# A change to a kernel

A Trainium2 kernel in Tile for eight cores. Each change is traced through the code before it is run; then its result is given, and at the end why.

## The inputs

From the reference program:

~~~python
kernel_name = 'mk_seq_preln_d1_jaxref_r8_b5619e'
_drawn_inputs = setup_float32
def setup_float32(seed: int=0):
    np.random.seed(seed)
    _w = jnp.asarray
    def _L0_attn_setup():
        import jax, jax.numpy as jnp
        import numpy as np
        NUM_HEADS = 16
        key = jax.random.key(0)
        ks = jax.random.split(key, 9)
        B, S, D = (2, 256, 256)
        scale = 1.0 / np.sqrt(D).astype(np.float32)
        x = jax.random.normal(ks[0], (B, S, D), jnp.float32)
        wq = jax.random.normal(ks[1], (D, D), jnp.float32) * scale
        wk = jax.random.normal(ks[2], (D, D), jnp.float32) * scale
        wv = jax.random.normal(ks[3], (D, D), jnp.float32) * scale
        wo = jax.random.normal(ks[4], (D, D), jnp.float32) * scale
        bq = jax.random.normal(ks[5], (D,), jnp.float32) * 0.02
        bk = jax.random.normal(ks[6], (D,), jnp.float32) * 0.02
        bv = jax.random.normal(ks[7], (D,), jnp.float32) * 0.02
        bo = jax.random.normal(ks[8], (D,), jnp.float32) * 0.02
        return {'x': x, 'wq': wq, 'bq': bq, 'wk': wk, 'bk': bk, 'wv': wv, 'bv': bv, 'wo': wo, 'bo': bo}
    _L0_attn_in = _L0_attn_setup()
    def _L0_ffn_setup():
        import jax, jax.numpy as jnp
        import numpy as np
        NUM_EXPERTS = 64
        TOP_K = 8
        HIDDEN = 256
        INTER = 128
        key = jax.random.key(0)
        k1, k2, k3, k4 = jax.random.split(key, 4)
        scale = 1.0 / np.sqrt(HIDDEN)
        hidden_states = jax.random.normal(k1, (4, 256, HIDDEN), dtype=jnp.float32)
        gate_w = jax.random.normal(k2, (NUM_EXPERTS, HIDDEN), dtype=jnp.float32) * scale
        w13 = jax.random.normal(k3, (NUM_EXPERTS, 2 * INTER, HIDDEN), dtype=jnp.float32) * scale
        w2 = jax.random.normal(k4, (NUM_EXPERTS, HIDDEN, INTER), dtype=jnp.float32) * (1.0 / np.sqrt(INTER))
        return {'hidden_states': hidden_states, 'gate_w': gate_w, 'w13': w13, 'w2': w2}
    _L0_ffn_in = _L0_ffn_setup()
    _d = {'L0_attn_x': _L0_attn_in['x'], 'L0_attn_wq': _L0_attn_in['wq'], 'L0_attn_bq': _L0_attn_in['bq'], 'L0_attn_wk': _L0_attn_in['wk'], 'L0_attn_bk': _L0_attn_in['bk'], 'L0_attn_wv': _L0_attn_in['wv'], 'L0_attn_bv': _L0_attn_in['bv'], 'L0_attn_wo': _L0_attn_in['wo'], 'L0_attn_bo': _L0_attn_in['bo'], 'L0_ffn_gate_w': _L0_ffn_in['gate_w'], 'L0_ffn_w13': _L0_ffn_in['w13'], 'L0_ffn_w2': _L0_ffn_in['w2']}
    _x0 = _d['L0_attn_x']
    _d['L0_attn_x'] = jax.random.normal(jax.random.fold_in(jax.random.key(0), 1), (8, 256, 256), dtype=_x0.dtype)
    del _x0
    return _d
def setup_float32(seed=0):
    import zlib
    import numpy as np
    out = dict(_drawn_inputs(seed))
    spreads = {}
    factors = {'L0_attn_bq': 8.0, 'L0_attn_bk': 8.0, 'L0_attn_bv': 2.694, 'L0_attn_bo': 2.777}
    for name, (base, spread) in spreads.items():
        noise = np.random.default_rng([zlib.crc32(name.encode()), seed]).standard_normal(out[name].shape)
        drawn = base * np.exp(spread * noise) if base else spread * noise
        out[name] = jnp.asarray(drawn.astype(out[name].dtype))
    for name, factor in factors.items():
        out[name] = (out[name] * factor).astype(out[name].dtype)
    return out
def setup_inputs():
    return {k: jnp.asarray(v).astype(jnp.bfloat16) for k, v in setup_float32(0).items()}
~~~

## The kernel

This version passes the check below.

~~~python
import concourse.bass as bass
import concourse.tile as tile
from concourse import mybir
from concourse.masks import make_identity
from contextlib import ExitStack
ALL = ("core_a", "core_b", "hbm")
GROUPS = [list(range(8))]
BF = mybir.dt.bfloat16
F32 = mybir.dt.float32
I32 = mybir.dt.int32
AF = mybir.ActivationFunctionType
OP = mybir.AluOpType
AX = mybir.AxisListType
ENG = {mybir.EngineType.PE, mybir.EngineType.Activation, mybir.EngineType.DVE}
CAP = 32
OVT = 32
KOV = 3
def input_shard_spec():
    return {"L0_attn_x": (ALL, None, None)}
def kernel(tc: tile.TileContext, ins: dict, outs: list) -> None:
    nc = tc.nc
    out = outs[0]
    x_d = ins["L0_attn_x"]
    w13_d = ins["L0_ffn_w13"].ap()
    w2_d = ins["L0_ffn_w2"].ap()
    with ExitStack() as es:
        one = es.enter_context(tc.sbuf_pool(name="one", bufs=1))
        work = es.enter_context(tc.sbuf_pool(name="work", bufs=2))
        hp = es.enter_context(tc.sbuf_pool(name="hp", bufs=8))
        psum = es.enter_context(tc.psum_pool(name="psum", bufs=2))
        def pb_(name, dt=F32, tag="b", bufs=5):
            return psum.tile([128, 512 if dt == F32 else 1024], dt, name=name, tag=tag, bufs=bufs)
        def pl_(name, dt=F32):
            return pb_(name, dt, "l", 2)
        def T(shape, dt, name):
            return one.tile(shape, dt, name=name)
        def vcopy(o, i):
            nc.vector.tensor_copy(o, i)
        def acopy(o, i):
            nc.scalar.copy(out=o, in_=i)
        nc.scalar.preload_act_table_set("natural_log_exp_and_others")
        x_sb = T([128, 2, 256], BF, "x_sb")
        wqk = T([128, 2, 2, 256], BF, "wqk")
        wvo = T([128, 2, 2, 256], BF, "wvo")
        brow = T([1, 4, 256], BF, "brow")
        gw = T([64, 256], BF, "gw")
        w13 = T([128, 8, 2, 256], BF, "w13")
        w2 = T([128, 8, 2, 128], BF, "w2")
        wload = lambda n: ins["L0_attn_" + n].ap().rearrange("(t p) d -> p t d", p=128)
        nc.sync.dma_start(out=x_sb[:], in_=x_d[0].rearrange("(t p) d -> p t d", p=128))
        nc.scalar.dma_start(out=wqk[:, 0], in_=wload("wq"))
        pid = nc.sync.partition_id()
        nc.scalar.dma_start(out=wqk[:, 1], in_=wload("wk"))
        for i, n in enumerate(("bq", "bk")):
            nc.scalar.dma_start(out=brow[:, i], in_=ins["L0_attn_" + n][:].unsqueeze(0))
        nc.sync.dma_start(out=wvo[:, 0], in_=wload("wv"))
        for h in range(2):
            nc.sync.dma_start(out=w13[:, 4 * h:4 * h + 4],
                              in_=w13_d[bass.ds(pid * 8 + 4 * h, 4)].rearrange("e (g p) h -> p e g h", p=128))
        nc.sync.dma_start(out=wvo[:, 1], in_=wload("wo"))
        nc.sync.dma_start(out=w2[:], in_=w2_d[bass.ds(pid * 8, 8)].rearrange("e (p t) i -> p e t i", t=2))
        eps = T([128, 1], F32, "eps")
        nc.gpsimd.memset(eps[:], 1e-5)
        ident = T([128, 128], BF, "ident")
        make_identity(nc, ident[:])
        wqkT = T([128, 2, 2, 16, 32], BF, "wqkT")
        bpad = T([1, 2, 16, 32], BF, "bpad")
        ones = T([128, 128], BF, "ones")
        nc.gpsimd.memset(ones[:], 1.0)
        wz = T([128, 512], BF, "wz")
        nc.vector.memset(wz[:], 0.0)
        nc.vector.memset(wqkT[:], 0.0)
        nc.vector.memset(bpad[:], 0.0)
        cmask = T([128, 128], BF, "cmask")
        nc.gpsimd.affine_select(out=cmask[:], in_=ones[:], compare_op=OP.is_ge, fill=0.0, base=0,
                                pattern=[[1, 128]], channel_multiplier=-1)
        vaug = T([128, 2, 16, 17], BF, "vaug")
        for i, n in ((2, "bv"), (3, "bo")):
            nc.gpsimd.dma_start(out=brow[:, i], in_=ins["L0_attn_" + n][:].unsqueeze(0))
        nc.gpsimd.dma_start(out=gw[:], in_=ins["L0_ffn_gate_w"][:, :])
        nc.gpsimd.memset(vaug[:, :, :, 16:17], 1.0)
        iota1 = T([128, 32], BF, "iota1")
        nc.gpsimd.iota(iota1[:], pattern=[[1, 32]], base=1, channel_multiplier=0, allow_small_or_imprecise_dtypes=True)
        iota4 = T([128, 32, 4], BF, "iota4")
        nc.gpsimd.iota(iota4[:], pattern=[[1, 32], [0, 4]], base=1, channel_multiplier=0, allow_small_or_imprecise_dtypes=True)
        revp = T([1, 64], F32, "revp")
        nc.gpsimd.iota(revp[:], pattern=[[1, 64]], base=1, channel_multiplier=0, allow_small_or_imprecise_dtypes=True)
        xn = T([128, 2, 256], BF, "xn")
        xnT = T([128, 2, 256], BF, "xnT")
        wvoT = T([128, 2, 2, 256], BF, "wvoT")
        bcol = T([128, 8], F32, "bcol")
        qkT = T([128, 2, 4, 256], BF, "qkT")
        pT = T([128, 16, 384], BF, "pT")
        x1 = T([128, 2, 256], F32, "x1")
        xn2 = T([128, 2, 256], BF, "xn2")
        xn2T = T([128, 2, 256], BF, "xn2T")
        gwT = T([128, 2, 64], BF, "gwT")
        w13T = T([128, 2, 8, 256], BF, "w13T")
        w2T = T([128, 8, 256], BF, "w2T")
        attn = T([128, 2, 256], BF, "attn")
        attnT = T([128, 2, 256], BF, "attnT")
        def tps(ps, srcs, width=128):
            for i, s in enumerate(srcs):
                nc.tensor.transpose(ps[: s.shape[1], width * i:width * i + s.shape[0]], s,
                                    ident[: s.shape[0], : s.shape[0]])
        def quad(src):
            return [src[:, t, 128 * k:128 * k + 128] for k in range(2) for t in range(2)]
        def transpose_act(src, dst, engs):
            for t in range(2):
                ps = pb_("tp", BF)
                tps(ps, [src[:, t, 128 * k:128 * k + 128] for k in range(2)])
                engs[t](dst[:, :, 128 * t:128 * t + 128], ps[:, 0:256].rearrange("p (k c) -> p k c", k=2))
        heater = psum.tile([128, 512], F32, name="heater", tag="h", bufs=1)
        def heat(n):
            for i in range(n):
                nc.tensor.matmul(heater[:], lhsT=wz[:, 0:128], rhs=wz[:], start=True, stop=True)
        def ln_bn(st, x, t):
            nc.vector.bn_stats(out=st[:, t], in_=x[:, t, :])
        def ln_new():
            return work.tile([128, 2, 6], F32, name="st", tag="st")
        def ln_stats(st, nmr=None):
            mv = work.tile([128, 2, 2], F32, name="mv", tag="mv")
            rs = work.tile([128, 2], F32, name="rs", tag="rs")
            for t in range(2):
                nc.vector.bn_aggr(out=mv[:, t], in_=st[:, t])
            if nmr is not None:
                nc.gpsimd.tensor_scalar(nmr[:], mv[:, 1, 0:1], -1.0, None, op0=OP.mult)
            nc.scalar.activation(rs[:], mv[:, :, 1], AF.Ln, bias=eps[:])
            nc.scalar.activation(rs[:], rs[:], AF.Exp, scale=-0.5)
            return mv, rs
        def ln_apply(x, o, mv, rs):
            for t in range(2):
                nc.vector.tensor_scalar(o[:, t, :], x[:, t, :], mv[:, t, 0:1], rs[:, t:t + 1], op0=OP.subtract, op1=OP.mult)
        def bias_cols():
            pb = pb_("pb")
            for i in range(8):
                nc.tensor.matmul(pb[:, i:i + 1],
                                 lhsT=bpad[:, i // 4, 4 * (i % 4):4 * (i % 4) + 4, :].rearrange("p h d -> p (h d)"),
                                 rhs=ones[0:1, 0:1], start=True, stop=True)
            vcopy(bcol[:], pb[:, 0:8])
        def proj(g):
            pq = [pl_("pq"), pl_("pk")]
            for w in range(2):
                for k in range(2):
                    nc.tensor.matmul(pq[w][:, 0:256],
                                     lhsT=wqkT[:, w, k, 4 * g:4 * g + 4, :].rearrange("p h d -> p (h d)"),
                                     rhs=xnT[:, k], start=(k == 0), stop=(k == 1))
            nc.vector.tensor_scalar(qkT[:, 0, g], pq[0][:, 0:256], bcol[:, g:g + 1], None, op0=OP.add)
            if g == 0:
                nc.scalar.activation(qkT[:, 1, g], pq[1][:, 0:256], AF.Identity, bias=bcol[:, 4 + g:5 + g])
            else:
                nc.vector.tensor_scalar(qkT[:, 1, g], pq[1][:, 0:256], bcol[:, 4 + g:5 + g], None, op0=OP.add)
        def wvo_prep(w, eng):
            ps = pb_("tpv", BF)
            tps(ps, quad(wvo[:, w]))
            eng(wvoT[:, w].rearrange("p k c -> p (k c)"), ps[:, 0:512])
        def vproj(t):
            pv = pb_("pv")
            nc.tensor.matmul(pv[:, 0:256], lhsT=ones[0:1, :], rhs=brow[:, 2], start=True, stop=False)
            for k in range(2):
                nc.tensor.matmul(pv[:, 0:256], lhsT=xnT[:, k, 128 * t:128 * t + 128], rhs=wvoT[:, 0, k], start=False, stop=(k == 1))
            vcopy(vaug[:, t, :, 0:16], pv[:, 0:256].rearrange("p (h d) -> p h d", d=16))
        w13b = [(e, g, k) for e in range(8) for k in range(2) for g in range(2)]
        def wprep_t(i):
            ps = pb_("tpw", BF)
            if i < 4:
                tps(ps, [w13[:, e, g, 128 * k:128 * k + 128] for e, g, k in w13b[8 * i:8 * i + 8]])
            elif i < 6:
                tps(ps, [w2[:, e, t] for e in range(4 * i - 16, 4 * i - 12) for t in range(2)])
            else:
                tps(ps, [gw[:, 128 * k:128 * k + 128] for k in range(2)], width=64)
            return ps
        def wprep_e(i, ps, eng):
            if i < 4:
                eng(w13T[:, :, 2 * i:2 * i + 2, :].rearrange("p k e c -> p e k c"),
                    ps[:].rearrange("p (e k c) -> p e k c", e=2, k=2))
            elif i < 6:
                eng(w2T[:, 4 * i - 16:4 * i - 12, :].rearrange("p e c -> p (e c)"), ps[:])
            else:
                eng(gwT[:].rearrange("p k c -> p (k c)"), ps[:, 0:128])
        def wprep(i, eng):
            wprep_e(i, wprep_t(i), eng)
        def scores(g, js=range(4)):
            for j in js:
                ps = pb_("sc")
                b = 32 * j
                nc.tensor.matmul(ps[:, 0:256], lhsT=qkT[b:b + 32, 1, g, 0:128], rhs=qkT[b:b + 32, 0, g, :],
                                 start=True, stop=True, tile_position=(b, 0))
                nc.tensor.matmul(ps[:, 256:384], lhsT=qkT[b:b + 32, 1, g, 128:256], rhs=qkT[b:b + 32, 0, g, 128:256],
                                 start=True, stop=True, tile_position=(b, 0))
                nc.scalar.activation(pT[:, 4 * g + j, :], ps[:, 0:384], AF.Exp, scale=0.25)
        def masks(g, eng=nc.vector):
            for h0 in (4 * g, 4 * g + 2):
                diag = pT[:, h0:h0 + 2, :].rearrange("p h (b c) -> p h b c", c=128)[:, :, 0::2, :]
                eng.tensor_mul(diag, diag, cmask[:].unsqueeze(1).unsqueeze(1).to_broadcast([128, 2, 2, 128]))
        def pvm(g, po):
            for h in range(4 * g, 4 * g + 4):
                c = 17 * h
                nc.tensor.matmul(po[0][:, c:c + 17], lhsT=pT[:, h, 0:128], rhs=vaug[:, 0, h, :], start=True, stop=True)
            for h in range(4 * g, 4 * g + 4):
                c = 17 * h
                nc.tensor.matmul(po[1][:, c:c + 17], lhsT=pT[:, h, 128:256], rhs=vaug[:, 0, h, :], start=True, stop=False)
                nc.tensor.matmul(po[1][:, c:c + 17], lhsT=pT[:, h, 256:384], rhs=vaug[:, 1, h, :], start=False, stop=True)
        rec = T([128, 2, 16], F32, "rec")
        def residual(t):
            pps = pb_("pp%d" % t)
            nc.tensor.matmul(pps[:, 0:256], lhsT=ones[0:1, :], rhs=brow[:, 3], start=True, stop=False)
            nc.tensor.matmul(pps[:, 0:256], lhsT=ident[:], rhs=x_sb[:, t], start=False, stop=False)
            return pps
        def normalize(po, t):
            pr = po[t][:, 0:272].rearrange("p (h d) -> p h d", d=17)
            nc.vector.reciprocal(rec[:, t], pr[:, :, 16])
            nc.vector.tensor_mul(attn[:, t].rearrange("p (h d) -> p h d", d=16), pr[:, :, 0:16],
                                 rec[:, t].unsqueeze(2).to_broadcast([128, 16, 16]))
        def tp2(src, dst, t, eng):
            ps = pb_("tp", BF)
            tps(ps, [src[:, t, 128 * k:128 * k + 128] for k in range(2)])
            eng(dst[:, :, 128 * t:128 * t + 128], ps[:, 0:256].rearrange("p (k c) -> p k c", k=2))
        def oproj(pps, st, t):
            o = pps[:, 0:256]
            for k in range(2):
                nc.tensor.matmul(o, lhsT=attnT[:, k, 128 * t:128 * t + 128], rhs=wvoT[:, 1, k], start=False, stop=(k == 1))
            nc.vector.bn_stats(out=st[:, t], in_=o)
        S = T([128, 2, 2, 8, 32, 4], BF, "S")
        Sc = T([128, 2, 2, 8, 32, 4], BF, "Sc")
        ST = T([128, 2, 2, 8, 128], BF, "ST")
        PC = [(t, g) for t in range(2) for g in range(2)]
        snd = {p: T([128, 8, 2, 128], BF, "snd%d%d" % p) for p in PC}
        rcv = {p: T([128, 8, 2, 16, 2, 4], BF, "rcv%d%d" % p) for p in PC}
        ret = {p: T([128, 8, 256], BF, "ret%d%d" % p) for p in PC}
        rr = {p: T([128, 8, 256], BF, "rr%d%d" % p) for p in PC}
        y = T([128, 2, 256], BF, "y")
        every = [T([128, 8, 256], BF, "every%d" % t) for t in range(2)]
        A2A = "R P S F -> S P R F"
        AG = "R P F -> S P R F"
        def spread(src, t, g):
            return src[:, t].rearrange("p (r g j) -> p g r j", g=2, j=4)[:, g].unsqueeze(2).to_broadcast([128, 8, 32, 4])
        def slots(t, g, hs=(0, 8)):
            a, b = hs
            nc.vector.tensor_tensor(S[:, t, g, a:b], spread(posm, t, g)[:, a:b],
                                    iota4[:].unsqueeze(1).to_broadcast([128, b - a, 32, 4]), op=OP.is_equal)
        def gather_mm(t, g, engs):
            for h in range(2):
                for k in range(2):
                    ps = pb_("pgx")
                    nc.tensor.matmul(ps[:], lhsT=xn2[:, t, 128 * k:128 * k + 128],
                                     rhs=S[:, t, g, 4 * h:4 * h + 4].rearrange("p r c j -> p (r c j)"), start=True, stop=True)
                    engs[2 * h + k](snd[t, g][:, 4 * h:4 * h + 4, k], ps[:].rearrange("p (r s) -> p r s", r=4))
        good = T([128, 2, 2, 16], BF, "good")
        gcnt = T([1, 1], I32, "gcnt")
        def check_mark(t):
            nc.gpsimd.tensor_scalar(good[:, 0, t], rec[:, t], 1e-30, None, op0=OP.is_ge)
            nc.gpsimd.tensor_scalar(good[:, 1, t], rec[:, t], 1e20, None, op0=OP.is_le)
        def check_sums():
            pc = pl_("pc")
            nc.tensor.matmul(pc[0:1, 0:64], lhsT=ones[:, 0:1], rhs=good[:].rearrange("p a t h -> p (a t h)"), start=True, stop=True)
            with nc.allow_low_precision("integer counts"):
                nc.vector.tensor_reduce(gcnt[:], pc[0:1, 0:64], axis=AX.X, op=OP.add)
        call = T([128, 2, 64], BF, "call")
        msk = T([128, 2, 64], BF, "msk")
        posm = T([128, 2, 64], BF, "posm")
        m8 = T([128, 2, 8], F32, "m8")
        zp = T([128, 2, 64], F32, "zp")
        ex = T([128, 2, 64], F32, "ex")
        nm = T([128, 2], F32, "nm")
        sm = T([128, 2], F32, "sm")
        rc = T([128, 2], F32, "rc")
        te = lambda ap: ap.rearrange("p t e -> p (t e)")
        def ln2(st, mv, rs, t):
            nc.vector.bn_aggr(out=mv[:, t], in_=st[:, t])
            nc.scalar.activation(rs[:, t:t + 1], mv[:, t, 1:2], AF.Ln, bias=eps[:])
            nc.scalar.activation(rs[:, t:t + 1], rs[:, t:t + 1], AF.Exp, scale=-0.5)
        def logits(t):
            p = pl_("pl")
            for k in range(2):
                nc.tensor.matmul(p[:, 0:64], lhsT=xn2T[:, k, 128 * t:128 * t + 128], rhs=gwT[:, k], start=(k == 0), stop=(k == 1))
            return p
        def top(p, t):
            nc.vector.max(out=m8[:, t], in_=p[:, 0:64])
        def top_rest(p, t):
            nc.vector.match_replace(out=zp[:, t], in_to_replace=m8[:, t], in_values=p[:, 0:64], imm_value=-3.0e38)
        def top_mask(p, t):
            nc.vector.tensor_tensor(msk[:, t], zp[:, t], p[:, 0:64], op=OP.not_equal)
            pp = pb_("ppos")
            nc.tensor.matmul(pp[:, 0:64], lhsT=cmask[:], rhs=msk[:, t], start=True, stop=True)
            return pp
        def place(pp, t):
            nc.vector.tensor_mul(posm[:, t], pp[:, 0:64], msk[:, t])
        def softmax(p, t):
            nc.gpsimd.tensor_scalar(nm[:, t:t + 1], m8[:, t, 0:1], -1.0, None, op0=OP.mult)
            nc.scalar.activation(ex[:, t], p[:, 0:64], AF.Exp, bias=nm[:, t:t + 1], accum_out=sm[:, t:t + 1])
            nc.gpsimd.tensor_mul(ex[:, t], ex[:, t], msk[:, t])
        warm = T([1, 1], F32, "warm")
        def tail(po, heat_=lambda n: None, first=False):
            st = ln_new()
            mv = work.tile([128, 2, 2], F32, name="mv", tag="mv")
            rs = work.tile([128, 2], F32, name="rs", tag="rs")
            pps = [residual(0)]
            for t in range(2):
                normalize(po, t)
                if first:
                    check_mark(t)
            if first:
                wprep(6, acopy)
            tp2(attn, attnT, 0, acopy)
            tp2(attn, attnT, 1, acopy)
            oproj(pps[0], st, 0)
            pps.append(residual(1))
            ln2(st, mv, rs, 0)
            oproj(pps[1], st, 1)
            if first:
                check_sums()
            ln2(st, mv, rs, 1)
            for t in range(2):
                nc.vector.tensor_scalar(xn2[:, t, :], pps[t][:, 0:256], mv[:, t, 0:1], rs[:, t:t + 1], op0=OP.subtract, op1=OP.mult)
            heat_(3)
            tp2(xn2, xn2T, 0, vcopy)
            tp2(xn2, xn2T, 1, acopy)
            p0 = logits(0)
            for t in range(2):
                acopy(x1[:, t], pps[t][:, 0:256])
            top(p0, 0)
            p1 = logits(1)
            top_rest(p0, 0)
            top(p1, 1)
            heat_(2)
            q0 = top_mask(p0, 0)
            top_rest(p1, 1)
            heat_(1)
            q1 = top_mask(p1, 1)
            place(q0, 0)
            softmax(p0, 0)
            softmax(p1, 1)
            nc.scalar.activation(warm[:], sm[0:1, 0:1], AF.Silu)
            heat_(1)
            slots(0, 0, (0, 4))
            slots(0, 0, (4, 8))
            slots(0, 1)
            gather_mm(0, 0, [acopy, acopy, vcopy, acopy])
            place(q1, 1)
            gather_mm(0, 1, [acopy, vcopy, acopy, vcopy])
        def weights():
            nc.vector.reciprocal(rc[:], sm[:])
            nc.vector.tensor_mul(call[:], ex[:], rc[:].unsqueeze(2).to_broadcast([128, 2, 64]))
        with tc.manual_schedule(engines=ENG):
            heat(7)
            pw = []
            for w in range(2):
                ps = pb_("wtp", BF)
                tps(ps, quad(wqk[:, w]))
                pw.append(ps[:, 0:512].rearrange("p (a b) -> p a b", a=4))
            def wevac(w, k, eng):
                eng(wqkT[:, w, k, :, 0:16], pw[w][:, 2 * k:2 * k + 2].rearrange("p t (h d) -> p (t h) d", d=16))
            st = ln_new()
            for t in range(2):
                ln_bn(st, x_sb, t)
            mv, rs = ln_stats(st)
            ln_apply(x_sb, xn, mv, rs)
            wevac(0, 0, acopy)
            wevac(0, 1, acopy)
            vcopy(bpad[:, :, :, 0:16], brow[:, 0:2].rearrange("p w (h d) -> p w h d", d=16))
            wevac(1, 0, vcopy)
            transpose_act(xn, xnT, [acopy, vcopy])
            wevac(1, 1, acopy)
            bias_cols()
            proj(0)
            wvo_prep(0, vcopy)
            heat(1)
            scores(0, (0, 1))
            proj(1)
            scores(0, (2, 3))
            vproj(0)
            scores(1, (0, 1))
            proj(2)
            scores(1, (2, 3))
            vproj(1)
            scores(2, (0, 1))
            proj(3)
            masks(0, nc.gpsimd)
            scores(2, (2, 3))
            masks(1, nc.gpsimd)
            wprep(0, vcopy)
            scores(3, (0, 1))
            po = [pl_("po0"), pl_("po1")]
            pvm(0, po)
            scores(3, (2, 3))
            masks(2)
            pvm(1, po)
            wvo_prep(1, acopy)
            pvm(2, po)
            masks(3)
            wprep(1, acopy)
            pvm(3, po)
            tail(po, heat, True)
        ngood = nc.values_load(gcnt[0:1, 0:1], min_val=0, max_val=8192)
        with tc.If(ngood < 8192):
            mx = T([128, 2, 4], F32, "mx")
            mpad = T([128, 2, 128], BF, "mpad")
            nc.vector.memset(mpad[:], 0.0)
            pos = T([128, 2, 272], F32, "pos")
            with tc.For_i(0, 4, 1) as g:
                qg, kg = qkT[:, 0, bass.ds(g, 1)], qkT[:, 1, bass.ds(g, 1)]
                qs, ks = T([128, 256], BF, "qs"), T([128, 256], BF, "ks")
                vcopy(qs[:].unsqueeze(1), qg)
                vcopy(ks[:].unsqueeze(1), kg)
                for j in range(4):
                    b = 32 * j
                    for t in range(2):
                        nk = 128 * (t + 1)
                        ps = pb_("fsc")
                        sc = work.tile([128, 256], F32, name="fs", tag="fs")
                        nc.tensor.matmul(ps[:, 0:nk], lhsT=qs[b:b + 32, 128 * t:128 * t + 128], rhs=ks[b:b + 32, 0:nk],
                                         start=True, stop=True, tile_position=(b, 0))
                        vcopy(sc[:, 0:nk], ps[:, 0:nk])
                        nc.gpsimd.affine_select(out=sc[:, nk - 128:nk], in_=sc[:, nk - 128:nk], compare_op=OP.is_ge, fill=-3.0e38,
                                                base=0, pattern=[[-1, 128]], channel_multiplier=1)
                        nc.vector.tensor_reduce(mx[:, t, j:j + 1], sc[:, 0:nk], axis=AX.X, op=OP.max)
                nc.vector.tensor_scalar(mpad[:, :, 16::32], mx[:], -1.0, None, op0=OP.mult)
                ps = pb_("mtp", BF)
                tps(ps, [mpad[:, t] for t in range(2)])
                nc.vector.tensor_add(qs[:], qs[:], ps[:, 0:256])
                for j in range(4):
                    nc.gpsimd.affine_select(out=ks[32 * j:32 * j + 32], in_=ks[32 * j:32 * j + 32],
                                            compare_op=OP.not_equal, fill=1.0, base=-16, pattern=[[0, 256]], channel_multiplier=1)
                pe = T([128, 4, 384], BF, "pe")
                vg = T([128, 2, 4, 17], BF, "vg")
                vcopy(vg[:], vaug[:, :, bass.ds(g * 4, 4), :])
                pg = [pl_("pg0"), pl_("pg1")]
                for j in range(4):
                    ps = pb_("fe")
                    b, c = 32 * j, 17 * j
                    nc.tensor.matmul(ps[:, 0:256], lhsT=ks[b:b + 32, 0:128], rhs=qs[b:b + 32, :], start=True, stop=True,
                                     tile_position=(b, 0))
                    nc.tensor.matmul(ps[:, 256:384], lhsT=ks[b:b + 32, 128:256], rhs=qs[b:b + 32, 128:256],
                                     start=True, stop=True, tile_position=(b, 0))
                    nc.scalar.activation(pe[:, j], ps[:, 0:384], AF.Exp, scale=0.25)
                    for d in (0, 256):
                        nc.gpsimd.affine_select(out=pe[:, j, d:d + 128], in_=pe[:, j, d:d + 128], compare_op=OP.is_ge, fill=0.0,
                                                base=0, pattern=[[1, 128]], channel_multiplier=-1)
                    nc.tensor.matmul(pg[0][:, c:c + 17], lhsT=pe[:, j, 0:128], rhs=vg[:, 0, j], start=True, stop=True)
                    nc.tensor.matmul(pg[1][:, c:c + 17], lhsT=pe[:, j, 128:256], rhs=vg[:, 0, j], start=True, stop=False)
                    nc.tensor.matmul(pg[1][:, c:c + 17], lhsT=pe[:, j, 256:384], rhs=vg[:, 1, j], start=False, stop=True)
                for t in range(2):
                    vcopy(pos[:, t, bass.ds(g * 68, 68)], pg[t][:, 0:68])
            tail([pos[:, 0], pos[:, 1]])
        om = T([128, 2, 64], BF, "om")
        cov = T([128, 2, 64], BF, "cov")
        ot = T([128, 2], BF, "ot")
        rkm = T([128, 2], BF, "rkm")
        So = T([128, 2, OVT], BF, "So")
        SoT = T([OVT, 2, 128], BF, "SoT")
        icnt = T([1, 1], I32, "icnt")
        ind = T([1, 64], F32, "ind")
        key = T([1, 64], F32, "key")
        top = T([1, 8], F32, "top")
        eid = T([1, KOV], I32, "eid")
        pick = T([1, KOV, 64], BF, "pick")
        xo = T([128, 2, OVT], BF, "xo")
        co = T([64, OVT], BF, "co")
        sel = T([64, KOV, 128], BF, "sel")
        w13o = [T([128, 2, 256], BF, "w13o%d" % k) for k in range(KOV)]
        w2o = [T([128, 2, 128], BF, "w2o%d" % k) for k in range(KOV)]
        woT = [T([128, 6, 128], BF, "woT%d" % k) for k in range(KOV)]
        oh = T([128, KOV, OVT], BF, "oh")
        orow = T([OVT, 256], BF, "orow")
        ENG2 = ENG | {mybir.EngineType.Pool}
        with tc.collective(replica_groups=GROUPS, sems=10,
                           shared_outs=[rcv[p][:] for p in PC] + [rr[p][:] for p in PC] + [e[:] for e in every]) as cc:
            def send(i, dst, src, whole=None, **kw):
                inc = cc.remote_dma_broadcast_einops(dst, src, remote_sem=cc.sems[i], **kw)
                cc.wait_inc(cc.sems[i], inc, acquire=[whole if whole is not None else dst])
            def slots_c(t, g, eng=nc.vector):
                eng.tensor_tensor(Sc[:, t, g], S[:, t, g], spread(call, t, g), op=OP.mult)
            def gather_send(t, g):
                send(2 * t + g, rcv[t, g][:].rearrange("p r k a b j -> p r (k a b j)"),
                     snd[t, g][:].rearrange("p r a b -> p r (a b)"), rearrange=A2A)
            def gather(t, g, engs):
                gather_mm(t, g, engs)
                gather_send(t, g)
            def over_mark():
                nc.vector.tensor_scalar(om[:], posm[:], float(CAP), None, op0=OP.is_gt)
                nc.vector.tensor_reduce(ot[:], om[:], axis=AX.X, op=OP.max)
                nc.vector.tensor_mul(cov[:], call[:], om[:])
            def over_rank():
                prk, pcs = pl_("prk"), pl_("pcs")
                nc.tensor.matmul(prk[:, 0:2], lhsT=cmask[:], rhs=ot[:], start=True, stop=False, skip_group_check=True)
                nc.tensor.matmul(prk[:, 1:2], lhsT=ones[:], rhs=ot[:, 0:1], start=False, stop=True, skip_group_check=True)
                nc.tensor.matmul(pcs[0:1, 0:128], lhsT=ones[:, 0:1], rhs=te(om[:]), start=True, stop=True)
                for t in range(2):
                    nc.tensor.matmul(pcs[0:1, 128:129], lhsT=ones[:, 0:1], rhs=ot[:, t:t + 1], start=(t == 0), stop=(t == 1))
                nc.vector.tensor_reduce(ind[:], pcs[0:1, 0:128].rearrange("p (t e) -> p e t", t=2), axis=AX.X, op=OP.add)
                nc.vector.tensor_mul(rkm[:], prk[:, 0:2], ot[:])
                nc.vector.scalar_tensor_tensor(key[:], ind[:], 0.0, revp[:], op0=OP.is_gt, op1=OP.mult)
                nc.vector.tensor_tensor(So[:], rkm[:].unsqueeze(2).to_broadcast([128, 2, OVT]),
                                        iota1[:, 0:OVT].unsqueeze(1).to_broadcast([128, 2, OVT]), op=OP.is_equal)
                nc.vector.max(out=top[:], in_=key[:])
                nc.vector.tensor_scalar(eid[:], top[:, 0:KOV], -1.0, 0.0, op0=OP.add, op1=OP.max)
                nc.vector.tensor_tensor(pick[:], key[:].unsqueeze(1).to_broadcast([1, KOV, 64]),
                                        top[:, 0:KOV].unsqueeze(2).to_broadcast([1, KOV, 64]), op=OP.is_equal)
                with nc.allow_low_precision("integer counts"):
                    nc.vector.scalar_tensor_tensor(icnt[:], pcs[0:1, 128:129], float(OVT), top[:, KOV:KOV + 1],
                                                   op0=OP.is_gt, op1=OP.add)
            def over_load():
                _, evs = nc.values_load_multi_w_load_instructions(eid[:], engines=[mybir.EngineType.SP], min_val=0, max_val=63)
                for k, ev in enumerate(evs):
                    nc.sync.dma_start(out=w13o[k][:], in_=w13_d[bass.ds(ev, 1)].rearrange("e (g p) h -> p (e g) h", p=128))
                    nc.sync.dma_start(out=w2o[k][:], in_=w2_d[bass.ds(ev, 1)].rearrange("e (p t) i -> p (e t) i", t=2))
            def over_gather():
                pov, psl = pl_("pov"), pl_("psl")
                for k in range(2):
                    for t in range(2):
                        nc.tensor.matmul(pov[:, OVT * k:OVT * k + OVT], lhsT=xn2[:, t, 128 * k:128 * k + 128], rhs=So[:, t],
                                         start=(t == 0), stop=(t == 1))
                for t in range(2):
                    nc.tensor.matmul(pov[0:64, 2 * OVT:3 * OVT], lhsT=cov[:, t], rhs=So[:, t], start=(t == 0), stop=(t == 1))
                for k in range(KOV):
                    nc.tensor.matmul(psl[0:64, 128 * k:128 * k + 128], lhsT=pick[0:1, k], rhs=ones[0:1, :], start=True, stop=True)
                acopy(xo[:].rearrange("p k c -> p (k c)"), pov[:, 0:2 * OVT])
                acopy(co[:], pov[0:64, 2 * OVT:3 * OVT])
                vcopy(sel[:].rearrange("p k c -> p (k c)"), psl[0:64, 0:128 * KOV])
            def over_misc():
                pst = pb_("pso", BF)
                for t in range(2):
                    nc.tensor.transpose(pst[0:OVT, 128 * t:128 * t + 128], So[:, t], ident[:])
                vcopy(SoT[:].rearrange("p t c -> p (t c)"), pst[0:OVT, 0:256])
            def over_w(k, eng):
                ps = pb_("otp", BF)
                tps(ps, [w13o[k][:, g, 128 * i:128 * i + 128] for g in range(2) for i in range(2)] + [w2o[k][:, t] for t in range(2)])
                eng(woT[k][:].rearrange("p a c -> p (a c)"), ps[:, 0:768])
            def over_up():
                pgo, puo, pcb = pl_("pgo"), pb_("puo"), pl_("pcb")
                for k in range(KOV):
                    for o, dst in ((0, pgo), (1, puo)):
                        for i in range(2):
                            nc.tensor.matmul(dst[:, OVT * k:OVT * k + OVT], lhsT=woT[k][:, 2 * o + i], rhs=xo[:, i],
                                             start=(i == 0), stop=(i == 1))
                    nc.tensor.matmul(pcb[:, OVT * k:OVT * k + OVT], lhsT=sel[:, k], rhs=co[:], start=True, stop=True)
                n = KOV * OVT
                sg = hp.tile([128, n], BF, name="sgo", tag="sgo", bufs=1)
                nc.scalar.activation(sg[:], pgo[:, 0:n], AF.Silu)
                ohf = oh[:].rearrange("p k c -> p (k c)")
                nc.vector.tensor_mul(ohf, sg[:], puo[:, 0:n])
                nc.vector.tensor_mul(ohf, ohf, pcb[:, 0:n])
            def over_down():
                poo = pl_("poo")
                for k in range(KOV):
                    nc.tensor.matmul(poo[0:OVT, 0:256], lhsT=oh[:, k], rhs=woT[k][:, 4:6].rearrange("p a c -> p (a c)"),
                                     start=(k == 0), stop=(k == KOV - 1))
                acopy(orow[:], poo[0:OVT, 0:256])
            hts = {}
            def up(t, g, js=range(4)):
                for j in js:
                    e = 4 * g + j
                    gu = pb_("gu")
                    for o in range(2):
                        for k in range(2):
                            nc.tensor.matmul(gu[:, 256 * o:256 * o + 256], lhsT=w13T[:, k, e, 128 * o:128 * o + 128],
                                             rhs=rcv[t, g][:, :, k, :, :, j].rearrange("p r a b -> p b r a"),
                                             start=(k == 0), stop=(k == 1))
                    sg = hp.tile([128, 256], BF, name="sg", tag="sg", bufs=3)
                    nc.scalar.activation(sg[:], gu[:, 0:256], AF.Silu)
                    hT = hp.tile([128, 2, 128], BF, name="hT", tag="hT")
                    nc.vector.tensor_mul(hT[:].rearrange("p b s -> p (b s)"), sg[:], gu[:, 256:512])
                    hts[t, g, j] = hT
            def down(t, g):
                for q in range(4):
                    ps = pb_("po")
                    for i in range(2):
                        b, j = q // 2, 2 * (q % 2) + i
                        nc.tensor.matmul(ps[:, 256 * i:256 * i + 256], lhsT=hts[t, g, j][:, b], rhs=w2T[:, 4 * g + j],
                                         start=True, stop=True)
                    (vcopy if q == 1 else acopy)(ret[t, g][:, 2 * q:2 * q + 2].rearrange("p a d -> p (a d)"), ps[:])
                send(4 + 2 * t + g, rr[t, g][:].rearrange_multi_partition("(c a) r d -> c a r d", a=8),
                     ret[t, g][:].rearrange_multi_partition("(s c) a d -> s c a d", s=8), whole=rr[t, g][:],
                     rearrange="R S c a d -> S c a R d")
            def stt(t, g, eng):
                ps = pb_("pst", BF)
                for r in range(8):
                    nc.tensor.transpose(ps[:, 128 * r:128 * r + 128], Sc[:, t, g, r].rearrange("p c j -> p (c j)"), ident[:])
                eng(ST[:, t, g].rearrange("p r c -> p (r c)"), ps[:])
            accs = {}
            def combine(t, g):
                if g == 0:
                    accs[t] = pl_("acc%d" % t)
                for r in range(8):
                    nc.tensor.matmul(accs[t][:, 0:256], lhsT=ST[:, t, g, r], rhs=rr[t, g][:, r],
                                     start=(g == 0 and r == 0), stop=(t == 1 and g == 1 and r == 7))
            def combine_over(t):
                nc.tensor.matmul(accs[t][:, 0:256], lhsT=SoT[:, t], rhs=orow[:], start=False, stop=(t == 0))
            def result(t):
                nc.vector.tensor_add(y[:, t].rearrange("p (c i) -> p c i", i=2),
                                     accs[t][:, 0:256].rearrange("p (i c) -> p c i", i=2),
                                     x1[:, t].rearrange("p (c i) -> p c i", i=2))
                send(8 + t, every[t][:], y[:, t], repeat=AG)
                ov = out.rearrange("r (t p) f -> p r t f", p=128)
                for q in range(2):
                    nc.sync.dma_start(out=ov[:, 4 * q:4 * q + 4, t], in_=every[t][:, 4 * q:4 * q + 4])
            with tc.manual_schedule(engines=ENG2):
                gather_send(0, 0)
                gather_send(0, 1)
                slots(1, 0)
                wprep(2, acopy)
                wprep(4, vcopy)
                wprep(3, acopy)
                gather(1, 0, [acopy, vcopy, acopy, acopy])
                weights()
                slots(1, 1)
                up(0, 0)
                gather(1, 1, [acopy, vcopy, acopy, vcopy])
                wprep(5, vcopy)
                over_mark()
                over_rank()
                over_load()
                up(0, 1, (0,))
                down(0, 0)
                slots_c(0, 0)
                up(0, 1, (1, 2, 3))
                over_gather()
                over_misc()
                up(1, 0, (0,))
                down(0, 1)
                slots_c(0, 1)
                slots_c(1, 0, nc.gpsimd)
                slots_c(1, 1, nc.gpsimd)
                stt(0, 0, vcopy)
                up(1, 0, (1, 2, 3))
                over_w(0, vcopy)
                over_w(1, acopy)
                down(1, 0)
                over_w(2, vcopy)
                stt(0, 1, vcopy)
                up(1, 1)
                over_up()
                stt(1, 0, vcopy)
                down(1, 1)
                over_down()
            nres = nc.values_load(icnt[0:1, 0:1], min_val=0, max_val=256)
            with tc.If(nres > 0):
                nc.vector.memset(SoT[:], 0.0)
                rkey = T([1, 64], F32, "rkey")
                nex = T([1, 1], F32, "nex")
                nexi = T([1, 1], I32, "nexi")
                rtop = T([1, 8], F32, "rtop")
                ei = T([1, 1], I32, "ei")
                vcopy(rkey[:], key[:])
                nc.vector.tensor_scalar(ind[:], key[:], 0.0, None, op0=OP.is_gt)
                nc.vector.tensor_reduce(nex[:], ind[:], axis=AX.X, op=OP.add)
                vcopy(nexi[:], nex[:])
                nx = nc.values_load(nexi[0:1, 0:1], min_val=0, max_val=64)
                w13e = T([128, 2, 256], BF, "w13e")
                w2e = T([128, 2, 128], BF, "w2e")
                wT = T([128, 6, 128], BF, "wT")
                ce = T([128, 2, 1], F32, "ce")
                with tc.For_i(0, nx, 1):
                    nc.vector.max(out=rtop[:], in_=rkey[:])
                    nc.vector.tensor_scalar(ei[:], rtop[:, 0:1], -1.0, None, op0=OP.add)
                    nc.vector.tensor_scalar(ind[:], rkey[:], rtop[:, 0:1], None, op0=OP.not_equal)
                    nc.vector.tensor_mul(rkey[:], rkey[:], ind[:])
                    ev = nc.values_load(ei[0:1, 0:1], min_val=0, max_val=63)
                    nc.sync.dma_start(out=w13e[:], in_=w13_d[bass.ds(ev, 1)].rearrange("e (g p) h -> p (e g) h", p=128))
                    nc.sync.dma_start(out=w2e[:], in_=w2_d[bass.ds(ev, 1)].rearrange("e (t p) i -> p (e t) i", p=128))
                    vcopy(ce[:], cov[:, :, bass.ds(ev, 1)])
                    ps = pb_("ftp", BF)
                    tps(ps, [w13e[:, g, 128 * k:128 * k + 128] for g in range(2) for k in range(2)] + [w2e[:, t] for t in range(2)])
                    vcopy(wT[:].rearrange("p a c -> p (a c)"), ps[:, 0:768])
                    gu = pb_("fgu")
                    for o in range(2):
                        for k in range(2):
                            nc.tensor.matmul(gu[:, 256 * o:256 * o + 256], lhsT=wT[:, 2 * o + k], rhs=xn2T[:, k],
                                             start=(k == 0), stop=(k == 1))
                    sg = hp.tile([128, 256], BF, name="fsg", tag="sg", bufs=3)
                    nc.scalar.activation(sg[:], gu[:, 0:256], AF.Silu)
                    h = hp.tile([128, 256], BF, name="fh", tag="hT")
                    nc.vector.tensor_mul(h[:], sg[:], gu[:, 256:512])
                    po = pb_("fpo")
                    for t in range(2):
                        nc.tensor.matmul(po[:, 256 * t:256 * t + 256], lhsT=h[:, 128 * t:128 * t + 128],
                                         rhs=wT[:, 4:6].rearrange("p a c -> p (a c)"), start=True, stop=True)
                        nc.vector.scalar_tensor_tensor(x1[:, t], po[:, 256 * t:256 * t + 256], ce[:, t], x1[:, t],
                                                       op0=OP.mult, op1=OP.add)
            with tc.manual_schedule(engines=ENG):
                combine(0, 0)
                stt(1, 1, acopy)
                combine(0, 1)
                combine_over(0)
                result(0)
                combine(1, 0)
                combine_over(1)
                combine(1, 1)
                result(1)
~~~

## The check

Each version is built for the chip and then run in the instruction-level simulator with its race detector on. The run must end, and the outputs must be finite and agree with the reference within bounds. A version can fail by a data race, a semaphore race, a deadlock, NaN or inf, wrong values, a read of memory that it has not written, or a refusal by the build. The simulator fills memory that was never written with NaN and refuses most reads of bytes that still belong to an earlier tile. Tile gives a tile its slot at its first write; tiles of one tag take their slots in the order in which the code first writes them, while other ready work may be reordered; a deadlock over slots is found when the kernel is built.

## Change 1, to the kernel above

~~~diff
--- before.py
+++ after.py
@@ -28,7 +28,7 @@
         work = es.enter_context(tc.sbuf_pool(name="work", bufs=2))
         hp = es.enter_context(tc.sbuf_pool(name="hp", bufs=8))
         psum = es.enter_context(tc.psum_pool(name="psum", bufs=2))
-        def pb_(name, dt=F32, tag="b", bufs=5):
+        def pb_(name, dt=F32, tag="b", bufs=6):
             return psum.tile([128, 512 if dt == F32 else 1024], dt, name=name, tag=tag, bufs=bufs)
         def pl_(name, dt=F32):
             return pb_(name, dt, "l", 2)
@@ -110,8 +110,9 @@
                 ps = pb_("tp", BF)
                 tps(ps, [src[:, t, 128 * k:128 * k + 128] for k in range(2)])
                 engs[t](dst[:, :, 128 * t:128 * t + 128], ps[:, 0:256].rearrange("p (k c) -> p k c", k=2))
-        heater = psum.tile([128, 512], F32, name="heater", tag="h", bufs=1)
         def heat(n):
+            if n:
+                heater = pb_("heater")
             for i in range(n):
                 nc.tensor.matmul(heater[:], lhsT=wz[:, 0:128], rhs=wz[:], start=True, stop=True)
         def ln_bn(st, x, t):
@@ -178,6 +179,12 @@
                 eng(w2T[:, 4 * i - 16:4 * i - 12, :].rearrange("p e c -> p (e c)"), ps[:])
             else:
                 eng(gwT[:].rearrange("p k c -> p (k c)"), ps[:, 0:128])
+        def wprep_h(i, ps, h, eng):
+            if i < 4:
+                eng(w13T[:, :, 2 * i + h, :], ps[:, 512 * h:512 * h + 512].rearrange("p (k c) -> p k c", k=2))
+            else:
+                e = 4 * i - 16 + 2 * h
+                eng(w2T[:, e:e + 2, :].rearrange("p e c -> p (e c)"), ps[:, 512 * h:512 * h + 512])
         def wprep(i, eng):
             wprep_e(i, wprep_t(i), eng)
         def scores(g, js=range(4)):
@@ -275,7 +282,7 @@
             for k in range(2):
                 nc.tensor.matmul(p[:, 0:64], lhsT=xn2T[:, k, 128 * t:128 * t + 128], rhs=gwT[:, k], start=(k == 0), stop=(k == 1))
             return p
-        def top(p, t):
+        def top_max(p, t):
             nc.vector.max(out=m8[:, t], in_=p[:, 0:64])
         def top_rest(p, t):
             nc.vector.match_replace(out=zp[:, t], in_to_replace=m8[:, t], in_values=p[:, 0:64], imm_value=-3.0e38)
@@ -291,7 +298,10 @@
             nc.scalar.activation(ex[:, t], p[:, 0:64], AF.Exp, bias=nm[:, t:t + 1], accum_out=sm[:, t:t + 1])
             nc.gpsimd.tensor_mul(ex[:, t], ex[:, t], msk[:, t])
         warm = T([1, 1], F32, "warm")
-        def tail(po, heat_=lambda n: None, first=False):
+        def weights():
+            nc.vector.reciprocal(rc[:], sm[:])
+            nc.vector.tensor_mul(call[:], ex[:], rc[:].unsqueeze(2).to_broadcast([128, 2, 64]))
+        def tail(po, first=False):
             st = ln_new()
             mv = work.tile([128, 2, 2], F32, name="mv", tag="mv")
             rs = work.tile([128, 2], F32, name="rs", tag="rs")
@@ -303,6 +313,8 @@
             if first:
                 wprep(6, acopy)
             tp2(attn, attnT, 0, acopy)
+            if first:
+                p2 = wprep_t(2)
             tp2(attn, attnT, 1, acopy)
             oproj(pps[0], st, 0)
             pps.append(residual(1))
@@ -310,38 +322,17 @@
             oproj(pps[1], st, 1)
             if first:
                 check_sums()
+                wprep_h(2, p2, 0, acopy)
             ln2(st, mv, rs, 1)
             for t in range(2):
                 nc.vector.tensor_scalar(xn2[:, t, :], pps[t][:, 0:256], mv[:, t, 0:1], rs[:, t:t + 1], op0=OP.subtract, op1=OP.mult)
-            heat_(3)
+            if first:
+                heat(2)
             tp2(xn2, xn2T, 0, vcopy)
-            tp2(xn2, xn2T, 1, acopy)
-            p0 = logits(0)
             for t in range(2):
                 acopy(x1[:, t], pps[t][:, 0:256])
-            top(p0, 0)
-            p1 = logits(1)
-            top_rest(p0, 0)
-            top(p1, 1)
-            heat_(2)
-            q0 = top_mask(p0, 0)
-            top_rest(p1, 1)
-            heat_(1)
-            q1 = top_mask(p1, 1)
-            place(q0, 0)
-            softmax(p0, 0)
-            softmax(p1, 1)
-            nc.scalar.activation(warm[:], sm[0:1, 0:1], AF.Silu)
-            heat_(1)
-            slots(0, 0, (0, 4))
-            slots(0, 0, (4, 8))
-            slots(0, 1)
-            gather_mm(0, 0, [acopy, acopy, vcopy, acopy])
-            place(q1, 1)
-            gather_mm(0, 1, [acopy, vcopy, acopy, vcopy])
-        def weights():
-            nc.vector.reciprocal(rc[:], sm[:])
-            nc.vector.tensor_mul(call[:], ex[:], rc[:].unsqueeze(2).to_broadcast([128, 2, 64]))
+            if first:
+                wprep_h(2, p2, 1, acopy)
         with tc.manual_schedule(engines=ENG):
             heat(7)
             pw = []
@@ -391,7 +382,7 @@
             masks(3)
             wprep(1, acopy)
             pvm(3, po)
-            tail(po, heat, True)
+            tail(po, True)
         ngood = nc.values_load(gcnt[0:1, 0:1], min_val=0, max_val=8192)
         with tc.If(ngood < 8192):
             mx = T([128, 2, 4], F32, "mx")
@@ -443,6 +434,7 @@
                 for t in range(2):
                     vcopy(pos[:, t, bass.ds(g * 68, 68)], pg[t][:, 0:68])
             tail([pos[:, 0], pos[:, 1]])
+        Sd = T([128, 8, 32, 4], BF, "Sd")
         om = T([128, 2, 64], BF, "om")
         cov = T([128, 2, 64], BF, "cov")
         ot = T([128, 2], BF, "ot")
@@ -471,6 +463,11 @@
                 cc.wait_inc(cc.sems[i], inc, acquire=[whole if whole is not None else dst])
             def slots_c(t, g, eng=nc.vector):
                 eng.tensor_tensor(Sc[:, t, g], S[:, t, g], spread(call, t, g), op=OP.mult)
+            def slots_p(t, g, a):
+                sub = Sd[:, a:a + 4]
+                nc.gpsimd.tensor_tensor(sub, spread(posm, t, g)[:, a:a + 4],
+                                        iota4[:].unsqueeze(1).to_broadcast([128, 4, 32, 4]), op=OP.subtract)
+                nc.gpsimd.tensor_scalar(S[:, t, g, a:a + 4], sub, 0.0, None, op0=OP.is_equal)
             def gather_send(t, g):
                 send(2 * t + g, rcv[t, g][:].rearrange("p r k a b j -> p r (k a b j)"),
                      snd[t, g][:].rearrange("p r a b -> p r (a b)"), rearrange=A2A)
@@ -596,18 +593,45 @@
                 for q in range(2):
                     nc.sync.dma_start(out=ov[:, 4 * q:4 * q + 4, t], in_=every[t][:, 4 * q:4 * q + 4])
             with tc.manual_schedule(engines=ENG2):
+                tp2(xn2, xn2T, 1, vcopy)
+                p0 = logits(0)
+                p1 = logits(1)
+                p4 = wprep_t(4)
+                top_max(p0, 0)
+                wprep_h(4, p4, 0, vcopy)
+                top_rest(p0, 0)
+                top_max(p1, 1)
+                heat(1)
+                q0 = top_mask(p0, 0)
+                top_rest(p1, 1)
+                heat(1)
+                q1 = top_mask(p1, 1)
+                place(q0, 0)
+                softmax(p0, 0)
+                softmax(p1, 1)
+                nc.scalar.activation(warm[:], sm[0:1, 0:1], AF.Silu)
+                slots(0, 0, (0, 4))
+                slots(0, 0, (4, 8))
+                heat(1)
+                gather_mm(0, 0, [vcopy, acopy, vcopy, acopy])
                 gather_send(0, 0)
+                slots(0, 1)
+                p3 = wprep_t(3)
+                wprep_h(4, p4, 1, acopy)
+                place(q1, 1)
+                slots_p(1, 1, 0)
+                gather_mm(0, 1, [acopy, acopy, vcopy, acopy])
                 gather_send(0, 1)
+                slots_p(1, 1, 4)
                 slots(1, 0)
-                wprep(2, acopy)
-                wprep(4, vcopy)
-                wprep(3, acopy)
+                wprep_e(3, p3, vcopy)
                 gather(1, 0, [acopy, vcopy, acopy, acopy])
                 weights()
-                slots(1, 1)
-                up(0, 0)
-                gather(1, 1, [acopy, vcopy, acopy, vcopy])
-                wprep(5, vcopy)
+                up(0, 0, (0, 1))
+                p5 = wprep_t(5)
+                gather(1, 1, [acopy, vcopy, acopy, acopy])
+                up(0, 0, (2, 3))
+                wprep_e(5, p5, vcopy)
                 over_mark()
                 over_rank()
                 over_load()
~~~

### Trace

1. Hunks in the diff's order.
- `pb_`: tag "b" goes from 5 to 6 slots.
- `heater` (tag "h", 1 slot) is removed; `heat(n)` takes a "b" tile per call.
- `wprep_h` is new: it evacuates half of a `wprep_t` tile into `w13T` or `w2T`.
- `top` is renamed `top_max`; `weights` moves up.
- `tail` loses `heat_`. It gains `p2` and `heat(2)`, and its second half from `tp2(xn2, xn2T, 1, ...)` onward leaves; x1 copies stay.
- `Sd` is new, [128,8,32,4] bf16, 2 KiB per partition.
- `slots_p` is new, two Pool instructions writing `S[:,1,1]`.
- The collective's schedule takes over routing, softmax and both first gathers, with `p4`, `p3` and `p5` split into transpose and evacuation.

2. PSUM size. The tags are now "b" with 6 and "l" with 2. Each tile is one bank: 512 fp32 or 1024 bf16 is 2 KiB. 6+2 = 8, as 5+2+1 was. The Trainium skill's PSUM page gives 8 banks per partition, so it fits exactly.

3. Names. Kernel scope later executes `top = T([1, 8], F32, "top")`. The old `top(p, t)` would now be called after that rebinding, but the moved calls read `top_max(p0, 0)`, which nothing rebinds. `over_rank` still reads the tile `top`. `weights` reads `rc`, `sm`, `call` and `ex`, all kernel-scope tiles. `p2` is assigned and used only under `if first`. `heater` is bound whenever n is nonzero, and every call has n at least 1.

4. `wprep_h` indices. For i=2, `w13b[16:24]` is e=4 then e=5, each with (k,g) in four 128-wide blocks. Half h covers columns 512h to 512h+511, viewed as k=2, c=256, into `w13T[:, :, 4+h, :]`, shape [128,2,256]. This matches `wprep_e`. For i=4, blocks are e=0..3 with t=0,1, so half 0 is e=0,1 and half 1 is e=2,3; e = 0+2h gives `w2T[:, 0:2]` and `w2T[:, 2:4]`. Sizes are 512 on both sides.

5. Are all expert weights written before use? `w13T` e=0..3 come from `wprep(0)` and `wprep(1)`, e=4,5 from the two halves of p2 in the first tail, and e=6,7 from `wprep_e(3, p3, vcopy)`, ahead of `up(0, 1, (0,))`. `w2T` e=0..3 come from both halves of p4, before `down(0, 0)`; e=4..7 from `wprep_e(5, p5, vcopy)`, before `down(0, 1)`. The fallback tail skips p2, yet the first tail always ran, so nothing is missing.

6. Routing data across the If. The first tail writes `xn2`, half 0 of `xn2T`, and `x1`. If the fallback runs, it writes all three again. The collective then does `tp2(xn2, xn2T, 1, vcopy)` before `logits(1)`, while `logits(0)` reads only columns 0 to 127, already written. The later `For_i` reads the whole of `xn2T`, complete by then. Softmax, masks and slots now run once, after the If, on the final `xn2`.

7. Is slot assignment a fixed rotation? The question matters: with a rotation of 6, T1=0, p4=1, heater=2, q0=3, heater=4, q1=5, heater=0, then the first `pgx` wants slot 1. p4's release needs `wprep_h(4, p4, 1, acopy)`, queued on ACT behind two `pgx` copies, which would be a cycle. The passing code settles it. There, with 5 slots, pp0, tpw, tp, tp, pp1 take five, and `tp2(xn2, xn2T, 0, vcopy)` would want pp0's slot, whose last reader `acopy(x1[:, t], ...)` sits behind `tp2(xn2, xn2T, 1, acopy)` on ACT. A rotation would have stuck there. So a free slot is taken, and live counts matter.

8. Live "b" tiles in the first schedule and tail. At the start: heater, two `wtp`, two `tp`, then `pb`; at most 5 are unavoidable at once, since `pw` ends at `wevac(1, 1, acopy)`. In the tail: pp0, tpw(6), tp, p2, tp, pp1 is six allocations, with tpw and both tp released by ACT copies that depend on nothing later. Then pp0, p2, pp1 stay, plus heater and the xn2 tp: 5 of 6. p2's second half waits only on earlier ACT work.

9. Live "b" tiles in the collective. PE order: T1, p0, p1, p4, heater, q0, heater, q1, heater, four `pgx`. By the first `pgx`, T1 is copied by the first DVE instruction, heaters end on PE, and q0 ends at `place(q0, 0)`, ahead of `slots(0, 0)`. Long holders are p4 and q1, leaving 4 for `pgx`. The `pgx` copies on DVE and ACT precede both `place(q1, 1)` and p4's second half, and need neither. p3 then joins p4 and q1, leaving 3 slots. p4 and q1 are released before the second gather's copies in their queues. In gather(1,0) p3 is evacuated first by DVE. p5 leaves 5 slots for gather(1,1) and the two `gu` tiles, whose readers come before p5's copy. No wait runs backwards.

10. Tag "l": p0 and p1 take both slots after `pc` is read by `tensor_reduce`. They are released at `softmax(p1, 1)`; the next "l" tiles are in `over_rank`, later. `hT` has 8 slots; at `down(0, 0)` five are live, so that closes.

11. Two engines in a bank. p4 is read by DVE, then by ACT; pps by DVE for `xn2` and ACT for `x1`; p0 by DVE and ACT. The Trainium skill's PSUM page says reads against reads collide too. These are accesses within one tile, and Tile serializes any same-bank pair of two engines within a tensor. Between successive tiles in a slot, the release depends on all accessors.

12. `slots_p` on Pool. Operands `posm`, `iota4`, `Sd` and `S` are in SBUF, so the Pool ban on PSUM is not touched. Each has three free dimensions, [4,32,4]; `slots_c(1, 0, nc.gpsimd)` passes the same stepped `spread` view to Pool. Values: `posm` is an integer 0 to 128, iota 1 to 32, the difference -32 to 127, all exact in bf16. `is_equal` with 0.0 gives 1 exactly where the old comparison did. An unselected expert gives -1 to -32, hence 0.

13. Order for `slots_p`. `place(q1, 1)` writes `posm[:, 1]` earlier in code; calls with a=0 and a=4 cover all 8 of r, both before `gather(1, 1, ...)`. The Trainium skill's GPSIMD page warns that consecutive Pool instructions do not join the cores, but both instructions here stay in their own partitions, and Tile places the waits anyway. `slots_c(1, 1, nc.gpsimd)` only reads S.

14. Sends. Order is still 0, 1, 2, 3 on `cc.sems[0..3]`, each after its `gather_mm` fills `snd`. PE reaches `up(0, 0, (0, 1))`, which needs peers' send (0,0); on every core this precedes that wait, so no cross-core cycle. `cc` internals are not printed. Indices and acquires are unchanged.

15. Space: `Sd` adds 2 KiB. The larger tiles listed sum to roughly 160 KiB, well below about 208 KiB.

16. Weighing. No fault was found. The riskiest new access is holding p4 across the first gather's four `pgx` tiles; step 7's reading of the passing tail and the count of four remaining slots close it. Second is the Pool-made S, closed by exact integers and `place(q1, 1)` before it. The forecast is a pass.

Verdict before the run: it passes the check (chance of passing: 85 in 100).

### Result

The version passed the check.

## Why change 1 passed

A near version deadlocked:

~~~text
concourse.bass_interp.DeadlockException: Deadlock detected!
Tile fsc_565 (needed by I-544, BassTileConditionalBlock from kernel.py::389) is waiting for a slot of tag 'b' of pool 'psum' (bufs=6); only 1 of that tag's slots is held (by tpw_506), but this control-flow block can't start until as many are free as its body uses.
If the tiles on a line above must be live at the same time, raise bufs= for their tag or give some of them another tag.
Core 0, ins I-763, InstMatmult from kernel.py::104 deadlocked waiting for instruction I-723, InstTensorScalarPtr from kernel.py::329 to complete in instruction I-763
[cut]
~~~

From that version to this one:

~~~diff
--- before.py
+++ after.py
@@ -324,10 +324,9 @@
                 check_sums()
                 wprep_h(2, p2, 0, acopy)
-                p4 = wprep_t(4)
             ln2(st, mv, rs, 1)
             for t in range(2):
                 nc.vector.tensor_scalar(xn2[:, t, :], pps[t][:, 0:256], mv[:, t, 0:1], rs[:, t:t + 1], op0=OP.subtract, op1=OP.mult)
             if first:
-                heat(1)
+                heat(2)
             tp2(xn2, xn2T, 0, vcopy)
             for t in range(2):
@@ -335,5 +334,4 @@
             if first:
                 wprep_h(2, p2, 1, acopy)
-                return p4
         with tc.manual_schedule(engines=ENG):
             heat(7)
@@ -385,5 +383,5 @@
             wprep(1, acopy)
             pvm(3, po)
-            p4 = tail(po, True)
+            tail(po, True)
         ngood = nc.values_load(gcnt[0:1, 0:1], min_val=0, max_val=8192)
         with tc.If(ngood < 8192):
@@ -599,9 +597,10 @@
                 p0 = logits(0)
                 p1 = logits(1)
+                p4 = wprep_t(4)
                 top_max(p0, 0)
                 wprep_h(4, p4, 0, vcopy)
                 top_rest(p0, 0)
                 top_max(p1, 1)
-                heat(2)
+                heat(1)
                 q0 = top_mask(p0, 0)
                 top_rest(p1, 1)
~~~

The easiest place to break was `tc.If(ngood < 8192)`, which lies between the first schedule and the collective. The message states the deciding rule: a control-flow block cannot start until as many slots of a tag are free as its body uses.

In the near version `p4 = wprep_t(4)` stood in `tail`, and `return p4` carried the tile past the If. Its readers, `wprep_h(4, p4, 0, vcopy)` and `wprep_h(4, p4, 1, acopy)`, come only in the collective's schedule, after the block. The message shows `tpw_506` holding one "b" slot while `fsc_565`, in the block, waits with `bufs=6`. With five of six slots free the block still could not start, so the body needs all 6. The block waits for p4's release, and the release comes after the block. `tpw_506` is p4: the other `tpw` tiles written before the block, those of `wprep(0)`, `wprep(1)`, `wprep(6)` and p2, are all copied out before it.

This version allocates p4 after `p1 = logits(1)`, beyond the If. The other prepared tile, p2, does start in `tail`, but `wprep_h(2, p2, 1, acopy)` ends it there, so no "b" tile read after the block is held across it. Every routing tile (`p0`, `p1`, `q0`, `q1`) likewise begins after the block. The later `tc.If(nres > 0)` also uses "b", but `accs` are first written after it and carry tag "l".

On a chip. No chip run of this version is shown, and a pass in the simulator leaves that open.

The trace in hindsight. Steps 8 and 9 did the most: step 8 ends p2 inside `tail`, and step 9 places p4 after the If and counts four slots left for `pgx`. Step 15 overstates its margin: it sums only the larger tiles, and with the smaller ones and the pools' `bufs` the printed tiles come to roughly 200 KiB, close to the 208 KiB and not well below it. However, the trace never stated that the conditional block needs its body's slots free at once; step 6 crosses the If for data only, so the main risk was closed by facts, not by asking about it. Step 7's doubt about rotation and step 15's rough space sum are settled by the pass as far as the build goes. Step 14 rested partly on `cc` internals that are not printed; the run passed there.

To carry over. When a change moves PSUM tile allocations around a Tile If, list every tile of each tag that is first written before the block and last read after it, and check that enough slots remain for the whole body, including when the arm is not expected to run.
